# A change to a kernel

A Trainium2 kernel in Tile for eight cores. Each change is traced through the code before it is run; then its result is given, and at the end why.

## The inputs

From the reference program:

~~~python
kernel_name = 'mk_adj_seq_d1_adj_r2_ac45ef'
_drawn_inputs = setup_float32
def setup_float32(seed: int=0):
    np.random.seed(seed)
    _w = jnp.asarray
    def _rec_inputs():
        import jax
        import jax.numpy as jnp
        _gk = jax.random.key(0)
        x = -0.0005207 + 1.001 * jax.random.normal(jax.random.fold_in(_gk, 1), (8, 2048, 128), jnp.float32)
        _w = (1.0 + jnp.arange(2048, dtype=jnp.float32)) ** (-0.5)
        _w = _w / _w.mean()
        _pij = jnp.clip(0.000976562 * _w[:, None] * _w[None, :], 0.0, 1.0)
        _a = jax.random.uniform(jax.random.fold_in(_gk, 2), (8, 2048, 2048)) < _pij
        _a = jnp.logical_or(_a, jnp.eye(2048, dtype=bool))
        _af = _a.astype(jnp.float32)
        _af = _af * jax.random.uniform(jax.random.fold_in(_gk, 3), (8, 2048, 2048), jnp.float32, 0.05, 1)
        adj = _af
        return (x, adj)
    x, adj = _rec_inputs()
    def _L0_gnn_setup():
        import jax, jax.numpy as jnp
        import numpy as np
        ALPHA = 0.2
        key = jax.random.key(0)
        ks = jax.random.split(key, 6)
        B, N, F_IN, F_OUT = (4, 2048, 128, 128)
        return {'input': jax.random.normal(ks[0], (B, N, F_IN), dtype=jnp.float32), 'adj': jax.random.uniform(ks[1], (B, N, N), dtype=jnp.float32), 'W': jax.random.normal(ks[2], (F_IN, F_OUT), dtype=jnp.float32) * (np.sqrt(2.0) / np.sqrt(F_IN)), 'a1': jax.random.normal(ks[3], (F_OUT, 1), dtype=jnp.float32) * 0.1, 'a2': jax.random.normal(ks[4], (F_OUT, 1), dtype=jnp.float32) * 0.1, 'bias': jax.random.normal(ks[5], (N, F_OUT), dtype=jnp.float32) * 0.02}
    _L0_gnn_all = _L0_gnn_setup()
    _L0_gnn_in = {k: v for k, v in _L0_gnn_all.items() if k in ('W', 'a1', 'a2', 'bias')}
    del _L0_gnn_all
    return {'x': x, 'adj': adj, 'L0_gnn_W': _L0_gnn_in['W'], 'L0_gnn_a1': _L0_gnn_in['a1'], 'L0_gnn_a2': _L0_gnn_in['a2'], 'L0_gnn_bias': _L0_gnn_in['bias']}
def setup_float32(seed=0):
    import zlib
    import numpy as np
    out = dict(_drawn_inputs(seed))
    spreads = {}
    factors = {'L0_gnn_a1': 3.197, 'L0_gnn_a2': 2.793, 'L0_gnn_bias': 2.837}
    for name, (base, spread) in spreads.items():
        noise = np.random.default_rng([zlib.crc32(name.encode()), seed]).standard_normal(out[name].shape)
        drawn = base * np.exp(spread * noise) if base else spread * noise
        out[name] = jnp.asarray(drawn.astype(out[name].dtype))
    for name, factor in factors.items():
        out[name] = (out[name] * factor).astype(out[name].dtype)
    return out
def setup_inputs():
    return {k: jnp.asarray(v).astype(jnp.bfloat16) for k, v in setup_float32(0).items()}
~~~

## The kernel

This version passes the check below.

~~~python
from contextlib import ExitStack
from concourse import mybir, bass
from concourse.masks import make_identity
from concourse.replica_groups import get_cc_xor_peer_info
B, N, F = 8, 2048, 128
P = 128
NT = N // P
NC, CW = 4, 512
BF = mybir.dt.bfloat16
FH = mybir.dt.float16
F32 = mybir.dt.float32
ACT = mybir.ActivationFunctionType
ALU = mybir.AluOpType
AX = mybir.AxisListType
ET = mybir.EngineType
SW = 256
SLAB = "RRTTTTTT"
ADD = "DPDMMPMPMMPMPMDP"
XHAT = "ADAADADDDDDDDDDD"
ORDER = ("u0 u1 u3 u4 u7 p0 u2 u5 p1 p2 u6 u9 r0 p3 r1 r2 p4 u8 u13 r3 p5 u10 r4 p6 u15 r5 p7 u11 p8 u12 p9 r6 r7 p10 r8 "
         "p11 p12 r9 u14 p13 c0 r10 r11 p14 r12 r13 p15 r14")
POOL = "a1 a1 m3 m4 a5 m6 a5 m9 a7 m8 a7 a10 a10 m11 a12 a12 m13 a15 a15"
GATE = {4: 1, 5: 5, 6: 8, 7: 11}
UBUFS = 7
def input_shard_spec():
    return {
        "x": (("core_a", "core_b", "hbm"), None, None),
        "adj": (("core_a", "core_b", "hbm"), None, None),
    }
def kernel(tc, ins, outs):
    nc = tc.nc
    x, adj = ins["x"], ins["adj"]
    W, a1, a2, bias = ins["L0_gnn_W"], ins["L0_gnn_a1"], ins["L0_gnn_a2"], ins["L0_gnn_bias"]
    out = outs[0]
    with ExitStack() as stack:
        cpool = stack.enter_context(tc.sbuf_pool(name="const", bufs=1))
        epool = stack.enter_context(tc.sbuf_pool(name="ework", bufs=UBUFS))
        wpool = stack.enter_context(tc.sbuf_pool(name="work", bufs=3))
        spool = stack.enter_context(tc.sbuf_pool(name="small", bufs=4))
        yps = stack.enter_context(tc.psum_pool(name="yps", bufs=1))
        aps = stack.enter_context(tc.psum_pool(name="aps", bufs=2))
        xT = cpool.tile([P, N], BF, name="xT")
        xj = cpool.tile([P, NT, F], BF, name="xj")
        Wsb = cpool.tile([P, F], BF, name="Wsb")
        a12 = cpool.tile([P, 2], BF, name="a12")
        bi = cpool.tile([P, NT, F], BF, name="bi")
        adj_v = adj[0].rearrange("(t p) j -> p t j", p=P)
        slabs = [cpool.tile([P, NT * SW], BF, name=f"adj{k}") for k in range(N // SW)]
        def load_slab(k):
            if SLAB[k] == "R":
                return [nc.sync.dma_start(out=slabs[k][:].rearrange("p (t w) -> p t w", w=SW), in_=adj_v[:, :, SW * k:SW * (k + 1)])]
            return [nc.sync.dma_start_transpose(out=slabs[k][:, N * h:N * h + N], in_=adj[0][:, SW * k + P * h:SW * k + P * h + P])
                    for h in range(2)]
        nc.sync.dma_start(out=Wsb[:], in_=W[:, :])
        nc.sync.dma_start_transpose(out=xT[:], in_=x[0])
        nc.scalar.dma_start(out=a12[:, 0:1], in_=a1[:, :])
        nc.scalar.dma_start(out=a12[:, 1:2], in_=a2[:, :])
        ident = cpool.tile([P, P], BF, name="ident")
        make_identity(nc, ident[:])
        f08 = cpool.tile([P, N], FH, name="f08")
        f02 = cpool.tile([P, N], FH, name="f02")
        f2 = cpool.tile([P, NT], F32, name="f2")
        f2n = cpool.tile([P, NT], F32, name="f2n")
        wz = cpool.tile([P, 512], BF, name="wz")
        Z = cpool.tile([P, NT], F32, name="Z")
        wact = cpool.tile([P, 1], F32, name="wact")
        WT = cpool.tile([P, F], BF, name="WT")
        wsp = cpool.tile([P, 2, 2], BF, name="wsp")
        yT = cpool.tile([P, N], BF, name="yT")
        every = cpool.tile([P, B, NT * F], BF, name="every")
        sync_on = lambda d, m: tc.add_manual_dep(
            d.ins, m.ins.name, mybir.DependencyInfo(mybir.DependencyClass.Sync, mybir.DependencyReason.DATA), reason="pace the loads")
        with tc.manual_schedule(engines={ET.PE, ET.DVE, ET.Activation, ET.Pool, ET.SP}):
            for k in range(N // SW):
                if k not in GATE:
                    load_slab(k)
            nc.vector.memset(wz[:], 0.0)
            nc.scalar.activation(out=wact[:], in_=wz[:, 0:1], func=ACT.Exp)
            warm = aps.tile([P, 512], F32, name="warm", tag="aT")
            def warm_mm(n, w=512):
                for _ in range(n):
                    nc.tensor.matmul(warm[:, 0:w], lhsT=wz[:, 0:P], rhs=wz[:, 0:w], start=True, stop=True)
            warm_mm(4)
            wt_ps = yps.tile([P, F], BF, name="wt_ps", tag="y0")
            nc.tensor.transpose(wt_ps[:], Wsb[:], ident[:])
            warm_mm(1)
            nc.vector.tensor_copy(out=WT[:], in_=wt_ps[:])
            wa_ps = yps.tile([P, 2], F32, name="wa_ps", tag="y1")
            nc.tensor.matmul(wa_ps[:], lhsT=WT[:], rhs=a12[:], start=True, stop=True)
            warm_mm(4)
            nc.vector.tensor_copy(out=wsp[:, :, 0], in_=wa_ps[:])
            nc.vector.tensor_tensor(out=wsp[:, :, 1], in0=wa_ps[:], in1=wsp[:, :, 0], op=ALU.subtract)
            f2_ps = aps.tile([P, NT, 2], F32, name="f2_ps", tag="aT")
            f1_ps = [yps.tile([P, 512], F32, name=f"f1_{c}", tag=f"y{(c + 2) % 4}") for c in range(4)]
            for c in range(4):
                for h in range(2):
                    nc.tensor.matmul(f1_ps[c][:], lhsT=wsp[:, 0, h:h + 1].to_broadcast([P, P]), rhs=xT[:, 512 * c:512 * c + 512],
                                     start=(h == 0), stop=(h == 1))
                if c == 1:
                    for jt in range(NT):
                        nc.tensor.matmul(f2_ps[:, jt, :], lhsT=xT[:, P * jt:P * jt + P], rhs=wsp[:, 1, :], start=True, stop=True)
            def evac(eng, dst, c, scale):
                if eng is nc.vector:
                    eng.tensor_scalar(out=dst[:, 512 * c:512 * c + 512], in0=f1_ps[c][:], scalar1=scale, scalar2=None, op0=ALU.mult)
                else:
                    eng.activation(out=dst[:, 512 * c:512 * c + 512], in_=f1_ps[c][:], func=ACT.Copy, scale=scale)
            evac(nc.vector, f08, 0, 0.8)
            evac(nc.scalar, f08, 1, 0.8)
            nc.vector.tensor_reduce(out=f2[:], in_=f2_ps[:], axis=AX.X, op=ALU.add)
            nc.vector.tensor_scalar(out=f2n[:], in0=f2[:], scalar1=-0.8, scalar2=None, op0=ALU.mult)
            evac(nc.vector, f08, 2, 0.8)
            evac(nc.scalar, f08, 3, 0.8)
            for c in range(4):
                evac(nc.scalar, f02, c, 0.2)
            xj_ps = aps.tile([P, NT, F], BF, name="xj_ps", tag="aT")
            for jt in range(NT):
                nc.tensor.transpose(xj_ps[:, jt, :], xT[:, P * jt:P * jt + P], ident[:])
            nc.scalar.copy(out=xj[:], in_=xj_ps[:])
            us, ss, aTs, Pts, xhs, halves = {}, {}, {}, {}, {}, {}
            def st_u(jt):
                u = us[jt] = epool.tile([P, N], FH, name="u")
                nc.vector.tensor_scalar(out=u[:], in0=f08[:], scalar1=f2n[:, jt:jt + 1], scalar2=f2[:, jt:jt + 1],
                                        op0=ALU.max, op1=ALU.add)
                if ADD[jt] == "D":
                    nc.vector.tensor_tensor(out=u[:], in0=u[:], in1=f02[:], op=ALU.add)
            def st_a(jt):
                h = halves[jt] = halves.get(jt, -1) + 1
                sl = slice(1024 * h, 1024 * h + 1024)
                nc.gpsimd.tensor_tensor(out=us[jt][:, sl], in0=us[jt][:, sl], in1=f02[:, sl], op=ALU.add)
            def st_dma(jt):
                nc.gpsimd.dma_start(out=us[jt][:], in_=f02[:], accum_op=ALU.add)
            def st_t(jt):
                k, o = P * jt // SW, P * jt % SW
                if SLAB[k] == "T":
                    aTs[jt] = slabs[k][:, N * (jt % 2):N * (jt % 2) + N]
                    return
                aT = aps.tile([P, N], BF, name="aT", tag="aT")
                for t in range(NT):
                    nc.tensor.transpose(aT[:, t * P:(t + 1) * P], slabs[k][:, SW * t + o:SW * t + o + P], ident[:])
                aTs[jt] = aT[:]
            def st_m(jt):
                s = ss[jt] = wpool.tile([P, N], FH, name="s")
                m = nc.vector.tensor_tensor(out=s[:], in0=aTs[jt], in1=us[jt][:], op=ALU.mult)
                for k, after in GATE.items():
                    if after == jt:
                        for d in load_slab(k):
                            sync_on(d, m)
                if jt == max(GATE.values()):
                    d = nc.sync.dma_start(out=bi[:].rearrange("p (c k) f -> p c (k f)", c=4),
                                          in_=bias[:, :].rearrange("(c p k) f -> p c (k f)", c=4, k=4))
                    sync_on(d, m)
            def st_e(jt):
                Pt = Pts[jt] = wpool.tile([P, N], BF, name="Pt", bufs=4)
                nc.scalar.activation(out=Pt[:], in_=ss[jt][:], func=ACT.Exp, accum_out=Z[:, jt:jt + 1])
            def st_r(jt):
                rz = spool.tile([P, 1], F32, name="rz")
                nc.vector.reciprocal(out=rz[:], in_=Z[:, jt:jt + 1])
                xh = xhs[jt] = spool.tile([P, F], BF, name="xh")
                if XHAT[jt] == "D":
                    nc.vector.tensor_scalar(out=xh[:], in0=xj[:, jt, :], scalar1=rz[:], scalar2=None, op0=ALU.mult)
                else:
                    nc.scalar.activation(out=xh[:], in_=xj[:, jt, :], func=ACT.Copy, scale=rz[:])
            y = [yps.tile([P, 512], F32, name=f"y{c}", tag=f"y{c}") for c in range(4)]
            def st_y(jt):
                for c in range(4):
                    nc.tensor.matmul(y[c][:], lhsT=xhs[jt][:], rhs=Pts[jt][:, 512 * c:512 * c + 512],
                                     start=(jt == 0), stop=(jt == NT - 1))
            pool_order = POOL.split()
            cc = None
            st_t(0)
            for tok in ORDER.split():
                op, k = tok[0], int(tok[1:])
                if op == "u":
                    st_u(k)
                elif op == "p":
                    if k + 1 < NT:
                        st_t(k + 1)
                    st_m(k)
                    st_e(k)
                elif op == "c":
                    assert not pool_order
                    cc = stack.enter_context(tc.collective(replica_groups=[list(range(8))], shared_outs=[every[:]], sems=2 * NC))
                else:
                    st_r(k)
                    st_y(k)
                while pool_order and int(pool_order[0][1:]) in us:
                    pt = pool_order.pop(0)
                    if pt[0] == "a":
                        st_a(int(pt[1:]))
                    else:
                        st_dma(int(pt[1:]))
            o_ps = [aps.tile([P, 2, 512], F32, name=f"o_ps{h}", tag="aT") for h in range(2)]
            for c in range(4):
                o = o_ps[c // 2][:, c % 2, :]
                nc.tensor.matmul(o, lhsT=ident[:], rhs=bi[:, 4 * c:4 * c + 4, :], start=True, stop=False, skip_group_check=True)
                for k in range(4):
                    nc.tensor.matmul(o[:, k * P:(k + 1) * P], lhsT=xT[:, 512 * c + k:512 * c + 512:4], rhs=ident[:],
                                     start=False, stop=False, skip_group_check=True)
            st_r(NT - 1)
            st_y(NT - 1)
            def copy(c, dst, src):
                if c % 2 == 0:
                    nc.scalar.copy(out=dst, in_=src)
                else:
                    nc.vector.tensor_copy(out=dst, in_=src)
            def rows(c):
                o = o_ps[c // 2][:, c % 2, :]
                for k in range(4):
                    nc.tensor.matmul(o[:, k * P:(k + 1) * P], lhsT=yT[:, 512 * c + k:512 * c + 512:4], rhs=Wsb[:],
                                     start=False, stop=(k == 3), skip_group_check=True)
            for c in range(2):
                copy(c, yT[:, 512 * c:512 * c + 512], y[c][:])
            for c in range(4):
                rows(c)
                if c < 2:
                    copy(c, yT[:, 512 * (c + 2):512 * (c + 2) + 512], y[c + 2][:])
                copy(c, every[:, 0, 512 * c:512 * c + 512], o_ps[c // 2][:, c % 2, :])
        out_v = out.rearrange("b (c p k) f -> p c b (k f)", c=4, k=4)
        for arm in tc.SwitchCoreId([ET.Pool, ET.SP], n=128):
            rank = arm.logical % 8
            info = {r: get_cc_xor_peer_info(arm.logical - rank + r, r) for r in range(1, 8)}
            near = [r for r in range(1, 8) if bin(info[r].peer_dma_mask).count("1") == 16]
            far = [r for r in range(1, 8) if r not in near]
            if rank:
                to = info[rank]
                for c in range(NC):
                    sl = slice(CW * c, CW * c + CW)
                    cc.remote_dma(every[:, rank, sl], every[:, 0, sl], remote_sem=cc.sems[c + (NC if rank in far else 0)],
                                  pid=to.peer_pid, routing_id=to.peer_routing_id, dma_engine_mask=to.peer_dma_mask)
            else:
                assert near == [1, 2, 3]
                cc.wait_entry_barrier(synchronizes=[])
                nc.sync.dma_start(out=out_v[:, :, 0, :], in_=every[:, 0, :].rearrange("p (c w) -> p c w", c=4))
                for g, (lo, hi) in enumerate([(1, 4), (4, 8)]):
                    n = sum(bin(info[r].peer_dma_mask).count("1") for r in range(lo, hi))
                    for c in range(NC):
                        sl = slice(CW * c, CW * c + CW)
                        cc.wait_inc(cc.sems[NC * g + c], n, acquire=[every[:, lo:hi, sl]])
                        nc.sync.dma_start(out=out_v[:, c, lo:hi, :], in_=every[:, lo:hi, sl])
~~~

## The check

Each version is built for the chip and then run in the instruction-level simulator with its race detector on. The run must end, and the outputs must be finite and agree with the reference within bounds. A version can fail by a data race, a semaphore race, a deadlock, NaN or inf, wrong values, a read of memory that it has not written, or a refusal by the build. The simulator fills memory that was never written with NaN and refuses most reads of bytes that still belong to an earlier tile. Tile gives a tile its slot at its first write; tiles of one tag take their slots in the order in which the code first writes them, while other ready work may be reordered; a deadlock over slots is found when the kernel is built.

## Change 1, to the kernel above

~~~diff
--- before.py
+++ after.py
@@ -13,20 +13,62 @@
 ALU = mybir.AluOpType
 AX = mybir.AxisListType
 ET = mybir.EngineType
-SW = 256
-SLAB = "RRTTTTTT"
-ADD = "DPDMMPMPMMPMPMDP"
-XHAT = "ADAADADDDDDDDDDD"
-ORDER = ("u0 u1 u3 u4 u7 p0 u2 u5 p1 p2 u6 u9 r0 p3 r1 r2 p4 u8 u13 r3 p5 u10 r4 p6 u15 r5 p7 u11 p8 u12 p9 r6 r7 p10 r8 "
-         "p11 p12 r9 u14 p13 c0 r10 r11 p14 r12 r13 p15 r14")
-POOL = "a1 a1 m3 m4 a5 m6 a5 m9 a7 m8 a7 a10 a10 m11 a12 a12 m13 a15 a15"
-GATE = {4: 1, 5: 5, 6: 8, 7: 11}
+KIND = "TRTTRTTTTTTTTTTT"
+ADD = "DPMPPMPMPDPMPPDP"
+XHAT = "ADAAAAADDDADDDDD"
+ORDER = ("u0 u3 t1 u2 u1 p0 p1 u5 u8 t4 r0 u4 u6 p2 p3 p4 u7 r1 u13 r2 r3 p5 u10 r4 p6 u11 p7 r5 p8 u9 u12 r6 p9 r7 r8 "
+         "p10 p11 r9 u15 p12 r10 p13 u14 p14 r11 r12 p15 r13 r14 r15")
+POOL = "a1 a1 a3 m2 a3 a4 a4 m5 a8 a6 a6 m7 a8 a10 m11 a10 a13 a12 a12 a13 a15 a15"
+GATE = [-1, -1, -1, -1, -1, 0, 2, 2, 5, 5, 7, 7, 8, 8, 11]
+BIAS_AFTER = 8
 UBUFS = 7
+Z_LO, Z_HI, F_MAX = 1e-25, 1e25, 200.0
 def input_shard_spec():
     return {
         "x": (("core_a", "core_b", "hbm"), None, None),
         "adj": (("core_a", "core_b", "hbm"), None, None),
     }
+def safe_y(nc, epool, wpool, spool, yps, ops, adj_sb, KIND, col, block, xT, xj, wsp, f2, ident, take_y):
+    H = N // 2
+    f1 = [epool.tile([P, H], F32, name=f"f1f{h}", tag="u") for h in range(2)]
+    for c in range(4):
+        ps = yps.tile([P, 512], F32, name="f1g", tag=f"y{c}")
+        for h in range(2):
+            nc.tensor.matmul(ps[:], lhsT=wsp[:, 0, h:h + 1].to_broadcast([P, P]), rhs=xT[:, 512 * c:512 * c + 512],
+                             start=(h == 0), stop=(h == 1))
+        nc.vector.tensor_copy(out=f1[c // 2][:, 512 * (c % 2):512 * (c % 2) + 512], in_=ps[:])
+    y = [yps.tile([P, 512], F32, name=f"yf{c}", tag=f"y{c}") for c in range(4)]
+    for jt in range(NT):
+        j = col[jt]
+        m = spool.tile([P, 4], F32, name="m")
+        z = spool.tile([P, 4], F32, name="zf")
+        s, Pt = [], wpool.tile([P, N], BF, name="Pf", tag="Pt", bufs=4)
+        for h in range(2):
+            e = epool.tile([P, H], F32, name="ef", tag="u")
+            nc.vector.tensor_scalar(out=e[:], in0=f1[h][:], scalar1=f2[:, j:j + 1], scalar2=None, op0=ALU.add)
+            nc.vector.scalar_tensor_tensor(out=e[:], in0=e[:], scalar=0.2, in1=e[:], op0=ALU.mult, op1=ALU.max)
+            if KIND[jt] == "T":
+                a = adj_sb[jt][:, H * h:H * h + H]
+            else:
+                ps = ops.tile([P, H], BF, name="aTf", tag="o3")
+                for t in range(8):
+                    nc.tensor.transpose(ps[:, t * P:(t + 1) * P], block(jt, 8 * h + t), ident[:])
+                a = ps[:]
+            nc.vector.tensor_tensor(out=e[:], in0=a, in1=e[:], op=ALU.mult)
+            nc.vector.tensor_reduce(out=m[:, h:h + 1], in_=e[:], axis=AX.X, op=ALU.max)
+            s.append(e)
+        nc.vector.tensor_tensor(out=m[:, 2:3], in0=m[:, 0:1], in1=m[:, 1:2], op=ALU.max)
+        nc.vector.tensor_scalar(out=m[:, 3:4], in0=m[:, 2:3], scalar1=-1.0, scalar2=None, op0=ALU.mult)
+        for h in range(2):
+            nc.scalar.activation(out=Pt[:, H * h:H * h + H], in_=s[h][:], func=ACT.Exp, bias=m[:, 3:4], accum_out=z[:, h:h + 1])
+        nc.vector.tensor_tensor(out=z[:, 2:3], in0=z[:, 0:1], in1=z[:, 1:2], op=ALU.add)
+        nc.vector.reciprocal(out=z[:, 3:4], in_=z[:, 2:3])
+        xh = spool.tile([P, F], BF, name="xf", tag="xh")
+        nc.vector.tensor_scalar(out=xh[:], in0=xj[:, j, :], scalar1=z[:, 3:4], scalar2=None, op0=ALU.mult)
+        for c in range(4):
+            nc.tensor.matmul(y[c][:], lhsT=xh[:], rhs=Pt[:, 512 * c:512 * c + 512], start=(jt == 0), stop=(jt == NT - 1))
+    for c in range(4):
+        take_y(c, y)
 def kernel(tc, ins, outs):
     nc = tc.nc
     x, adj = ins["x"], ins["adj"]
@@ -38,28 +80,43 @@
         wpool = stack.enter_context(tc.sbuf_pool(name="work", bufs=3))
         spool = stack.enter_context(tc.sbuf_pool(name="small", bufs=4))
         yps = stack.enter_context(tc.psum_pool(name="yps", bufs=1))
-        aps = stack.enter_context(tc.psum_pool(name="aps", bufs=2))
+        psum = stack.enter_context(ExitStack())
+        aps = psum.enter_context(tc.psum_pool(name="aps", bufs=2))
         xT = cpool.tile([P, N], BF, name="xT")
         xj = cpool.tile([P, NT, F], BF, name="xj")
         Wsb = cpool.tile([P, F], BF, name="Wsb")
         a12 = cpool.tile([P, 2], BF, name="a12")
         bi = cpool.tile([P, NT, F], BF, name="bi")
         adj_v = adj[0].rearrange("(t p) j -> p t j", p=P)
-        slabs = [cpool.tile([P, NT * SW], BF, name=f"adj{k}") for k in range(N // SW)]
-        def load_slab(k):
-            if SLAB[k] == "R":
-                return [nc.sync.dma_start(out=slabs[k][:].rearrange("p (t w) -> p t w", w=SW), in_=adj_v[:, :, SW * k:SW * (k + 1)])]
-            return [nc.sync.dma_start_transpose(out=slabs[k][:, N * h:N * h + N], in_=adj[0][:, SW * k + P * h:SW * k + P * h + P])
-                    for h in range(2)]
+        loads, col = [], {}
+        for k in range(NT):
+            last = next((l for l in reversed(loads) if l[0] == "R"), None)
+            if KIND[k] == "R" and last is not None and len(last[1]) == 1:
+                last[1].append(k)
+                continue
+            loads.append((KIND[k], [k], sum(1 if l[0] == "T" else 2 for l in loads)))
+        adj_sb = {}
+        for i, (kind, tiles, c0) in enumerate(loads):
+            tl = cpool.tile([P, N * len(tiles)], BF, name=f"adj{i}")
+            for h, k in enumerate(tiles):
+                adj_sb[k], col[k] = tl, c0 + h
+        def load(i):
+            kind, tiles, c0 = loads[i]
+            src = adj[0][:, P * c0:P * (c0 + len(tiles))]
+            dst = adj_sb[tiles[0]]
+            if kind == "T":
+                return nc.sync.dma_start_transpose(out=dst[:], in_=src)
+            return nc.sync.dma_start(out=dst[:].rearrange("p (t w) -> p t w", t=NT), in_=src.rearrange("(t p) j -> p t j", p=P))
         nc.sync.dma_start(out=Wsb[:], in_=W[:, :])
         nc.sync.dma_start_transpose(out=xT[:], in_=x[0])
         nc.scalar.dma_start(out=a12[:, 0:1], in_=a1[:, :])
-        nc.scalar.dma_start(out=a12[:, 1:2], in_=a2[:, :])
+        nc.gpsimd.dma_start(out=a12[:, 1:2], in_=a2[:, :])
         ident = cpool.tile([P, P], BF, name="ident")
         make_identity(nc, ident[:])
         f08 = cpool.tile([P, N], FH, name="f08")
         f02 = cpool.tile([P, N], FH, name="f02")
-        f2 = cpool.tile([P, NT], F32, name="f2")
+        f12 = cpool.tile([P, NT, 2], F32, name="f12")
+        f2 = f12[:, :, 1]
         f2n = cpool.tile([P, NT], F32, name="f2n")
         wz = cpool.tile([P, 512], BF, name="wz")
         Z = cpool.tile([P, NT], F32, name="Z")
@@ -67,13 +124,15 @@
         WT = cpool.tile([P, F], BF, name="WT")
         wsp = cpool.tile([P, 2, 2], BF, name="wsp")
         yT = cpool.tile([P, N], BF, name="yT")
+        ones = cpool.tile([P, 1], BF, name="ones")
+        flg = cpool.tile([1, 1], mybir.dt.int32, name="flg")
         every = cpool.tile([P, B, NT * F], BF, name="every")
         sync_on = lambda d, m: tc.add_manual_dep(
             d.ins, m.ins.name, mybir.DependencyInfo(mybir.DependencyClass.Sync, mybir.DependencyReason.DATA), reason="pace the loads")
         with tc.manual_schedule(engines={ET.PE, ET.DVE, ET.Activation, ET.Pool, ET.SP}):
-            for k in range(N // SW):
-                if k not in GATE:
-                    load_slab(k)
+            for i in range(len(loads)):
+                if GATE[i] < 0:
+                    load(i)
             nc.vector.memset(wz[:], 0.0)
             nc.scalar.activation(out=wact[:], in_=wz[:, 0:1], func=ACT.Exp)
             warm = aps.tile([P, 512], F32, name="warm", tag="aT")
@@ -83,14 +142,14 @@
             warm_mm(4)
             wt_ps = yps.tile([P, F], BF, name="wt_ps", tag="y0")
             nc.tensor.transpose(wt_ps[:], Wsb[:], ident[:])
-            warm_mm(1)
+            warm_mm(2)
             nc.vector.tensor_copy(out=WT[:], in_=wt_ps[:])
             wa_ps = yps.tile([P, 2], F32, name="wa_ps", tag="y1")
             nc.tensor.matmul(wa_ps[:], lhsT=WT[:], rhs=a12[:], start=True, stop=True)
             warm_mm(4)
             nc.vector.tensor_copy(out=wsp[:, :, 0], in_=wa_ps[:])
             nc.vector.tensor_tensor(out=wsp[:, :, 1], in0=wa_ps[:], in1=wsp[:, :, 0], op=ALU.subtract)
-            f2_ps = aps.tile([P, NT, 2], F32, name="f2_ps", tag="aT")
+            f2_ps = aps.tile([P, NT, 2, 2], F32, name="f2_ps", tag="aT")
             f1_ps = [yps.tile([P, 512], F32, name=f"f1_{c}", tag=f"y{(c + 2) % 4}") for c in range(4)]
             for c in range(4):
                 for h in range(2):
@@ -98,7 +157,7 @@
                                      start=(h == 0), stop=(h == 1))
                 if c == 1:
                     for jt in range(NT):
-                        nc.tensor.matmul(f2_ps[:, jt, :], lhsT=xT[:, P * jt:P * jt + P], rhs=wsp[:, 1, :], start=True, stop=True)
+                        nc.tensor.matmul(f2_ps[:, jt], lhsT=xT[:, P * jt:P * jt + P], rhs=wsp[:], start=True, stop=True)
             def evac(eng, dst, c, scale):
                 if eng is nc.vector:
                     eng.tensor_scalar(out=dst[:, 512 * c:512 * c + 512], in0=f1_ps[c][:], scalar1=scale, scalar2=None, op0=ALU.mult)
@@ -106,20 +165,31 @@
                     eng.activation(out=dst[:, 512 * c:512 * c + 512], in_=f1_ps[c][:], func=ACT.Copy, scale=scale)
             evac(nc.vector, f08, 0, 0.8)
             evac(nc.scalar, f08, 1, 0.8)
-            nc.vector.tensor_reduce(out=f2[:], in_=f2_ps[:], axis=AX.X, op=ALU.add)
-            nc.vector.tensor_scalar(out=f2n[:], in0=f2[:], scalar1=-0.8, scalar2=None, op0=ALU.mult)
+            nc.vector.tensor_reduce(out=f12[:], in_=f2_ps[:], axis=AX.X, op=ALU.add)
+            nc.vector.tensor_scalar(out=f2n[:], in0=f2, scalar1=-0.8, scalar2=None, op0=ALU.mult)
             evac(nc.vector, f08, 2, 0.8)
             evac(nc.scalar, f08, 3, 0.8)
             for c in range(4):
                 evac(nc.scalar, f02, c, 0.2)
-            xj_ps = aps.tile([P, NT, F], BF, name="xj_ps", tag="aT")
-            for jt in range(NT):
-                nc.tensor.transpose(xj_ps[:, jt, :], xT[:, P * jt:P * jt + P], ident[:])
-            nc.scalar.copy(out=xj[:], in_=xj_ps[:])
+            bad = cpool.tile([P, 3 * NT], BF, name="bad")
+            lim = cpool.tile([P, 3 * NT], F32, name="lim")
+            def flag(lo, hi, sl, src):
+                nc.vector.tensor_scalar(out=lim[:, sl], in0=src, scalar1=hi, scalar2=lo, op0=ALU.min, op1=ALU.max)
+                nc.vector.tensor_tensor(out=bad[:, sl], in0=lim[:, sl], in1=src, op=ALU.not_equal)
+            nc.gpsimd.memset(ones[:], 1.0)
+            flag(-F_MAX, F_MAX, slice(NT, 3 * NT), f12[:].rearrange("p t a -> p (t a)"))
+            xj_ps = [yps.tile([P, 8, F], BF, name=f"xj_ps{h}", tag=f"y{h + 2}") for h in range(2)]
+            def st_x():
+                for h in range(2):
+                    for jt in range(8):
+                        o = P * (8 * h + jt)
+                        nc.tensor.transpose(xj_ps[h][:, jt, :], xT[:, o:o + P], ident[:])
+                    nc.scalar.copy(out=xj[:, 8 * h:8 * h + 8, :], in_=xj_ps[h][:])
             us, ss, aTs, Pts, xhs, halves = {}, {}, {}, {}, {}, {}
             def st_u(jt):
-                u = us[jt] = epool.tile([P, N], FH, name="u")
-                nc.vector.tensor_scalar(out=u[:], in0=f08[:], scalar1=f2n[:, jt:jt + 1], scalar2=f2[:, jt:jt + 1],
+                c = col[jt]
+                u = us[jt] = epool.tile([P, N], FH, name="u", tag="u")
+                nc.vector.tensor_scalar(out=u[:], in0=f08[:], scalar1=f2n[:, c:c + 1], scalar2=f2[:, c:c + 1],
                                         op0=ALU.max, op1=ALU.add)
                 if ADD[jt] == "D":
                     nc.vector.tensor_tensor(out=u[:], in0=u[:], in1=f02[:], op=ALU.add)
@@ -129,111 +199,129 @@
                 nc.gpsimd.tensor_tensor(out=us[jt][:, sl], in0=us[jt][:, sl], in1=f02[:, sl], op=ALU.add)
             def st_dma(jt):
                 nc.gpsimd.dma_start(out=us[jt][:], in_=f02[:], accum_op=ALU.add)
+            def block(jt, t):
+                _, tiles, c0 = next(l for l in loads if jt in l[1])
+                o = P * (len(tiles) * t + col[jt] - c0)
+                return adj_sb[jt][:, o:o + P]
             def st_t(jt):
-                k, o = P * jt // SW, P * jt % SW
-                if SLAB[k] == "T":
-                    aTs[jt] = slabs[k][:, N * (jt % 2):N * (jt % 2) + N]
-                    return
-                aT = aps.tile([P, N], BF, name="aT", tag="aT")
-                for t in range(NT):
-                    nc.tensor.transpose(aT[:, t * P:(t + 1) * P], slabs[k][:, SW * t + o:SW * t + o + P], ident[:])
-                aTs[jt] = aT[:]
+                if KIND[jt] == "T":
+                    aTs[jt] = adj_sb[jt][:]
+                elif jt not in aTs:
+                    aT = aps.tile([P, N], BF, name="aT", tag="aT")
+                    for t in range(NT):
+                        nc.tensor.transpose(aT[:, t * P:(t + 1) * P], block(jt, t), ident[:])
+                    aTs[jt] = aT[:]
             def st_m(jt):
                 s = ss[jt] = wpool.tile([P, N], FH, name="s")
                 m = nc.vector.tensor_tensor(out=s[:], in0=aTs[jt], in1=us[jt][:], op=ALU.mult)
-                for k, after in GATE.items():
+                for i, after in enumerate(GATE):
                     if after == jt:
-                        for d in load_slab(k):
-                            sync_on(d, m)
-                if jt == max(GATE.values()):
+                        sync_on(load(i), m)
+                if jt == BIAS_AFTER:
                     d = nc.sync.dma_start(out=bi[:].rearrange("p (c k) f -> p c (k f)", c=4),
                                           in_=bias[:, :].rearrange("(c p k) f -> p c (k f)", c=4, k=4))
                     sync_on(d, m)
             def st_e(jt):
-                Pt = Pts[jt] = wpool.tile([P, N], BF, name="Pt", bufs=4)
+                Pt = Pts[jt] = wpool.tile([P, N], BF, name="Pt", tag="Pt", bufs=4)
                 nc.scalar.activation(out=Pt[:], in_=ss[jt][:], func=ACT.Exp, accum_out=Z[:, jt:jt + 1])
             def st_r(jt):
                 rz = spool.tile([P, 1], F32, name="rz")
                 nc.vector.reciprocal(out=rz[:], in_=Z[:, jt:jt + 1])
-                xh = xhs[jt] = spool.tile([P, F], BF, name="xh")
+                xh = xhs[jt] = spool.tile([P, F], BF, name="xh", tag="xh")
                 if XHAT[jt] == "D":
-                    nc.vector.tensor_scalar(out=xh[:], in0=xj[:, jt, :], scalar1=rz[:], scalar2=None, op0=ALU.mult)
+                    nc.vector.tensor_scalar(out=xh[:], in0=xj[:, col[jt], :], scalar1=rz[:], scalar2=None, op0=ALU.mult)
                 else:
-                    nc.scalar.activation(out=xh[:], in_=xj[:, jt, :], func=ACT.Copy, scale=rz[:])
-            y = [yps.tile([P, 512], F32, name=f"y{c}", tag=f"y{c}") for c in range(4)]
+                    nc.scalar.activation(out=xh[:], in_=xj[:, col[jt], :], func=ACT.Copy, scale=rz[:])
+            y = []
             def st_y(jt):
                 for c in range(4):
                     nc.tensor.matmul(y[c][:], lhsT=xhs[jt][:], rhs=Pts[jt][:, 512 * c:512 * c + 512],
                                      start=(jt == 0), stop=(jt == NT - 1))
             pool_order = POOL.split()
             cc = None
-            st_t(0)
             for tok in ORDER.split():
                 op, k = tok[0], int(tok[1:])
+                if op == "r" and k == NT - 1:
+                    break
                 if op == "u":
                     st_u(k)
+                elif op == "t":
+                    st_t(k)
                 elif op == "p":
-                    if k + 1 < NT:
-                        st_t(k + 1)
+                    st_t(k)
                     st_m(k)
                     st_e(k)
-                elif op == "c":
-                    assert not pool_order
-                    cc = stack.enter_context(tc.collective(replica_groups=[list(range(8))], shared_outs=[every[:]], sems=2 * NC))
+                    if k == 0:
+                        st_x()
+                        y += [yps.tile([P, 512], F32, name=f"y{c}", tag=f"y{c}") for c in range(4)]
                 else:
                     st_r(k)
                     st_y(k)
                 while pool_order and int(pool_order[0][1:]) in us:
                     pt = pool_order.pop(0)
-                    if pt[0] == "a":
-                        st_a(int(pt[1:]))
+                    (st_a if pt[0] == "a" else st_dma)(int(pt[1:]))
+                if cc is None and not pool_order and tok == "p15":
+                    cc = stack.enter_context(tc.collective(replica_groups=[list(range(8))], shared_outs=[every[:]], sems=6))
+            psum.close()
+            with tc.psum_pool(name="ops", bufs=1) as ops:
+                o_ps = {}
+                def start_rows(c):
+                    o = o_ps[c] = ops.tile([P, 512], F32, name=f"o{c}", tag=f"o{c}")
+                    nc.tensor.matmul(o[:], lhsT=ident[:], rhs=bi[:, 4 * c:4 * c + 4, :], start=True, stop=False, skip_group_check=True)
+                    for k in range(4):
+                        nc.tensor.matmul(o[:, k * P:(k + 1) * P], lhsT=xT[:, 512 * c + k:512 * c + 512:4], rhs=ident[:],
+                                         start=False, stop=False, skip_group_check=True)
+                def rows(c):
+                    for k in range(4):
+                        nc.tensor.matmul(o_ps[c][:, k * P:(k + 1) * P], lhsT=yT[:, 512 * c + k:512 * c + 512:4], rhs=Wsb[:],
+                                         start=False, stop=(k == 3), skip_group_check=True)
+                def copy(c, dst, src):
+                    if c % 2 == 0:
+                        nc.scalar.copy(out=dst, in_=src)
                     else:
-                        st_dma(int(pt[1:]))
-            o_ps = [aps.tile([P, 2, 512], F32, name=f"o_ps{h}", tag="aT") for h in range(2)]
-            for c in range(4):
-                o = o_ps[c // 2][:, c % 2, :]
-                nc.tensor.matmul(o, lhsT=ident[:], rhs=bi[:, 4 * c:4 * c + 4, :], start=True, stop=False, skip_group_check=True)
-                for k in range(4):
-                    nc.tensor.matmul(o[:, k * P:(k + 1) * P], lhsT=xT[:, 512 * c + k:512 * c + 512:4], rhs=ident[:],
-                                     start=False, stop=False, skip_group_check=True)
-            st_r(NT - 1)
-            st_y(NT - 1)
-            def copy(c, dst, src):
-                if c % 2 == 0:
-                    nc.scalar.copy(out=dst, in_=src)
-                else:
-                    nc.vector.tensor_copy(out=dst, in_=src)
-            def rows(c):
-                o = o_ps[c // 2][:, c % 2, :]
-                for k in range(4):
-                    nc.tensor.matmul(o[:, k * P:(k + 1) * P], lhsT=yT[:, 512 * c + k:512 * c + 512:4], rhs=Wsb[:],
-                                     start=False, stop=(k == 3), skip_group_check=True)
-            for c in range(2):
-                copy(c, yT[:, 512 * c:512 * c + 512], y[c][:])
-            for c in range(4):
-                rows(c)
-                if c < 2:
-                    copy(c, yT[:, 512 * (c + 2):512 * (c + 2) + 512], y[c + 2][:])
-                copy(c, every[:, 0, 512 * c:512 * c + 512], o_ps[c // 2][:, c % 2, :])
+                        nc.vector.tensor_copy(out=dst, in_=src)
+                def take_y(c, y):
+                    copy(c, yT[:, 512 * c:512 * c + 512], y[c][:])
+                for c in range(3):
+                    start_rows(c)
+                st_r(NT - 1)
+                flag(Z_LO, Z_HI, slice(0, NT), Z[:])
+                st_y(NT - 1)
+                fl = ops.tile([1, 3 * NT], F32, name="fl", tag="o3")
+                nc.tensor.matmul(fl[:], lhsT=ones[:], rhs=bad[:], start=True, stop=True)
+                take_y(0, y)
+                take_y(1, y)
+                nc.vector.tensor_reduce(out=flg[:], in_=fl[:], axis=AX.X, op=ALU.add)
+                take_y(2, y)
+                take_y(3, y)
+                unsafe = nc.values_load(flg[0:1, 0:1], engines=[ET.PE, ET.DVE, ET.Activation], min_val=0, max_val=P * 3 * NT)
+                with tc.If(unsafe > 0):
+                    safe_y(nc, epool, wpool, spool, yps, ops, adj_sb, KIND, col, block, xT, xj, wsp, f2, ident, take_y)
+                start_rows(3)
+                for c in range(4):
+                    rows(c)
+                    copy(c, every[:, 0, 512 * c:512 * c + 512], o_ps[c][:])
         out_v = out.rearrange("b (c p k) f -> p c b (k f)", c=4, k=4)
+        pieces = [((1,), 0, 4), ((4, 5), 0, 4), ((2, 3), 0, 2), ((6, 7), 0, 2), ((2, 3), 2, 4), ((6, 7), 2, 4)]
         for arm in tc.SwitchCoreId([ET.Pool, ET.SP], n=128):
             rank = arm.logical % 8
             info = {r: get_cc_xor_peer_info(arm.logical - rank + r, r) for r in range(1, 8)}
-            near = [r for r in range(1, 8) if bin(info[r].peer_dma_mask).count("1") == 16]
-            far = [r for r in range(1, 8) if r not in near]
             if rank:
                 to = info[rank]
                 for c in range(NC):
                     sl = slice(CW * c, CW * c + CW)
-                    cc.remote_dma(every[:, rank, sl], every[:, 0, sl], remote_sem=cc.sems[c + (NC if rank in far else 0)],
+                    sem = next(cc.sems[i] for i, (who, lo, hi) in enumerate(pieces) if rank in who and lo <= c < hi)
+                    cc.remote_dma(every[:, rank, sl], every[:, 0, sl], remote_sem=sem,
                                   pid=to.peer_pid, routing_id=to.peer_routing_id, dma_engine_mask=to.peer_dma_mask)
             else:
-                assert near == [1, 2, 3]
                 cc.wait_entry_barrier(synchronizes=[])
-                nc.sync.dma_start(out=out_v[:, :, 0, :], in_=every[:, 0, :].rearrange("p (c w) -> p c w", c=4))
-                for g, (lo, hi) in enumerate([(1, 4), (4, 8)]):
-                    n = sum(bin(info[r].peer_dma_mask).count("1") for r in range(lo, hi))
-                    for c in range(NC):
-                        sl = slice(CW * c, CW * c + CW)
-                        cc.wait_inc(cc.sems[NC * g + c], n, acquire=[every[:, lo:hi, sl]])
-                        nc.sync.dma_start(out=out_v[:, c, lo:hi, :], in_=every[:, lo:hi, sl])
+                def write(who, lo, hi):
+                    for b in who:
+                        nc.sync.dma_start(out=out_v[:, lo:hi, b, :],
+                                          in_=every[:, b, CW * lo:CW * hi].rearrange("p (c w) -> p c w", c=hi - lo))
+                write((0,), 0, 2)
+                write((0,), 2, 4)
+                for i, (who, lo, hi) in enumerate(pieces):
+                    n = (hi - lo) * sum(bin(info[r].peer_dma_mask).count("1") for r in who)
+                    cc.wait_inc(cc.sems[i], n, acquire=[every[:, who[0]:who[-1] + 1, CW * lo:CW * hi]])
+                    write(who, lo, hi)
~~~

### Trace

1. Hunks in order.
   - New constants KIND, ADD, XHAT, ORDER, POOL, GATE (now a list), BIAS_AFTER and the limits.
   - New function `safe_y`, using tags "u", "Pt", "xh", y0..y3, o3.
   - `aps` moves into its own ExitStack.
   - Slabs become 15 loads with a column map `col`; `a2` moves to the Pool queue.
   - `f12` replaces `f2`; `ones`, `flg`, `bad` and `lim` are new.
   - `f2_ps` gains a dimension, and `xj_ps` becomes two one-bank tiles on y2 and y3.
   - `st_t` becomes explicit, and the collective opens at p15 with 6 semaphores.
   - Pool `ops` replaces `aps` for the tail; a flag is loaded to registers and guards a `tc.If`.
   - The gather is regrouped into six `pieces`.

2. Does the load map cover every column once? KIND has T at 0, R at 1, T at 2 and 3, R at 4, then T up to 15. k=0 gives c0=0. k=1 has no earlier R, so c0=1. k=2 counts 1+2=3, and k=3 counts 4. k=4 appends to the R load, so col[4]=2. k=5 counts 1+2+1+1=5, and col[k]=k onward. This is a permutation. There are 15 loads and GATE has 15 entries. Load 1 is 256 columns wide: `block` gives `P*(2*t + col - c0)`, which matches a `(t w)` layout with w=256. A T load turns [2048,128] into [128,2048], the size of the tile.

3. Is each gated load issued before its reader? Load 5 (tile 6) follows m0; loads 6 and 7 (tiles 7, 8) follow m2; loads 8 and 9 follow m5; 10 and 11 follow m7; 12 and 13 follow m8; load 14 (tile 15) follows m11. Each is traced before its p. The bias goes out after m8, ahead of `start_rows`. The gates make SP wait only for earlier multiplies, so no cycle arises from them.

4. Do the Pool adds precede the multiplies? After u1: a1 a1 a3 m2 a3. After u4: a4 a4 m5 a8. After u6: a6 a6. After u7: m7 a8. After u10: a10. After u11: m11 a10 a13. After u12: a12 a12 a13. After u15: a15 a15. Tile 1 is complete before p1, 2, 3 and 4 before p2, 5 before p5, 6 before p6, 8 before p8, 10 and 11 before p10, 12 and 13 before p12. ADD marks exactly 2, 5, 7, 11 as M and 0, 9, 14 as D, agreeing with POOL.

5. Slots of "u", seven. Write order is 0,3,2,1,5,8,4,6,7,13,10,11,9,12,15,14. The eighth (u6) reuses u0, freed by p0; u7 reuses u1 after p1; u13 and u10 reuse u2 and u3; u11 reuses u4 after p4; u9 reuses u5 after p5; u12, u15, u14 reuse u6, u7, u8, all consumed. Every release lies earlier in the text. "Pt" has four: at e4 the live ones are 1,2,3,4, as r0 already consumed 0; at e14 they are 11..14. No slot waits on a later instruction.

6. PSUM in the main part: yps has 4 banks, aps has 2 slots of 4 KiB, 8 banks in all. Tag y2 carries f1_0, xj_ps0, y2; y3 carries f1_1, xj_ps1, y3. Can st_x block? Its transposes wait for the f08 and f02 evacuations of chunks 0 and 1, which are issued on ACT before e0. `nc.scalar.copy(out=xj[:, 8 * h:8 * h + 8, :]` follows e0 on ACT and precedes r0. The `y` tiles are first written at r0, after `y +=`. In aps, warm, f2_ps, aT(1) and aT(4) fill two slots in turn, each predecessor finished.

7. Is `f12` right? `rhs=wsp[:]` is indexed [which vector, hi/lo], so `f2_ps[:, jt]` is [P,2,2] and the X reduction adds hi and lo. `f2 = f12[:, :, 1]` is the a2 part. The other column serves only the range check. Tile 4's scalar uses col 2, matching `xj[:, col[jt], :]`.

8. Tail PSUM: `ops` has o0..o3, one bank each, after aps closes; with yps again 8. o3 goes to `fl`, then `aTf` (1024 bf16 = 2 KiB), then `start_rows(3)`. `fl` is read by the reduce before the If. Banks o0..o2 stay open across the If, each with one start=True over all 512 columns; as the Trainium skill states, clearing covers only the bank written, so work in y and o3 cannot disturb them.

9. Are the flag bytes written? `bad[:, NT:3*NT]` comes early from f12, and `bad[:, 0:NT]` after Z's last column, since `st_r(NT - 1)` follows e15. `ones` is set by Pool. `fl` is [1,48], wholly written. `flg` is int32, from a reduction of at most 6144, a 4-byte output of small whole numbers. Whether the builder takes int32 as an add-reduction output is not shown. One risk remains here, not a visible fault.

10. Is the branch taken? f1 has spread near 5, far below 200. Absent edges give exp(0)=1, so Z is around 2000 at least, while edges could raise it to perhaps 1e10 or more, still under 1e25. The flag is 0. The code inside uses only PE, DVE and ACT, the three engines in `engines=[...]`. Its operands are legal: one PSUM input per vector instruction, and each matmul within a bank. f1 takes two "u" slots, and e two per trip, of seven. `yT` is written before the If on either path.

11. Gather. Rank 1 sends four chunks on sem 0; 4 and 5 on sem 1; 2 and 3 use sem 2 for c<2 and sem 4 after; 6 and 7 use 3 and 5. `n = (hi - lo) * sum(...)` is the full count of every increment on that semaphore, so chunks sharing it cannot satisfy the wait early. The acquired slices are contiguous: 1:2, 4:6, 2:4, 6:8. After the waits, `write` covers each b and chunk once: 0 locally, then 1, 4, 5, 2, 3, 6, 7. The local write depends on the tracked copies into `every[:, 0]`.

12. Opening the collective: pool_order is empty by u15, so the test at "p15" succeeds, and the loop breaks only at r15. Closing `psum` after the collective was entered is out of nesting order for the outer stack, but aps is the newest tile pool. Builder limits on that, and on an If within a manual schedule, are not shown.

13. SBUF: adjacency still totals 64 KiB and additions are under 1 KiB per partition. The total, near 180 KiB, is well inside 208.

14. Forecast: no race, stale read or cycle found. The riskiest new access is the shared-semaphore gather, closed by `n = (hi - lo) * sum(...)`. The residual doubt is a build refusal around the int32 reduce or the If. A pass is expected.

Verdict before the run: it passes the check (chance of passing: 77 in 100).

### Result

The version was refused by the build.

~~~text
ValueError: Not accumulating in float32! This might be a precision bug. Fix or silence `with nc.allow_low_precision(reason=...):`
~~~

## Trying a fix

Step 9 raised this doubt: `flg` is int32, yet `nc.vector.tensor_reduce(out=flg[:], ..., op=ALU.add)` accumulates into it, hence "Not accumulating in float32!". The other add-reduction writes float32 `f12`. The sum needs a float32 tile, then a converting copy into `flg`, since `values_load` wants an integer.

~~~diff
--- before.py
+++ after.py
@@ -127,4 +127,5 @@
         ones = cpool.tile([P, 1], BF, name="ones")
         flg = cpool.tile([1, 1], mybir.dt.int32, name="flg")
+        flf = cpool.tile([1, 1], F32, name="flf")
         every = cpool.tile([P, B, NT * F], BF, name="every")
         sync_on = lambda d, m: tc.add_manual_dep(
@@ -292,5 +293,6 @@
                 take_y(0, y)
                 take_y(1, y)
-                nc.vector.tensor_reduce(out=flg[:], in_=fl[:], axis=AX.X, op=ALU.add)
+                nc.vector.tensor_reduce(out=flf[:], in_=fl[:], axis=AX.X, op=ALU.add)
+                nc.vector.tensor_copy(out=flg[:], in_=flf[:])
                 take_y(2, y)
                 take_y(3, y)
~~~

The sum is now float32, and the copy converts a whole number of at most 6144, which float32 holds exactly, to int32. Both run on the Vector engine with a tracked dependency, and `flf` adds only a few bytes per partition. The refusal may have hidden a second one at `values_load`, at `tc.If` within the manual schedule, or at the pool closed after the collective opens. A pass is likelier than not. Chance of passing: 77 in 100.

The patched version passed the check.

The patch cures the fault for the check: the sum is float32, the copy carries it into `flg`, and nothing of the change is given up. The pass clears the feared refusals at `values_load`, `tc.If` and the closed pool, but the patched version was not run on a chip. The try's "since `values_load` wants an integer" is not shown; the printed lines show only that `flg` is int32. No other printed reduction needs mending.

## Why change 1 failed

The rule comes from the message: the builder wants an add-reduction to accumulate in float32, unless the line is put under `nc.allow_low_precision(reason=...)`, which the message offers as the way to silence it. Before the change the kernel's one add-reduction wrote `f2`, which was F32, and no flag was counted. By the Trainium skill's VectorE page, fp32 compute is exact for integers below 2^24, so the objection is to the dtype and not to the value.

On a chip. The build refuses this version, so no program exists and nothing reaches a chip.

The trace in hindsight. Step 9 reached the line and wrote "Whether the builder takes int32 as an add-reduction output is not shown", then left the point as "not a visible fault". It rested on the output being 4 bytes wide and the numbers small, which speaks to value and layout and not to the builder's dtype check.

The printed code gave the contrast: `f12` is F32, as was the earlier `f2`. A refusal by the build was listed among the ways to fail, so the one add-reduction in the diff that does not write float32 was the place to rank first. The patched version passed with that dtype mended, so the step's other operands there did not stand in the way.

Step 6 puts the `f08` and `f02` evacuations of chunks 0 and 1 all on ACT, but `evac(nc.vector, f08, 0, 0.8)` runs chunk 0 of `f08` on VectorE. That evacuation is also issued before the first multiply, so the step's conclusion that `st_x` cannot block still holds. The loads, Pool order and semaphore counts in steps 2 to 4 and 11 recount correctly, and step 14's doubt named the right line but weighed it too low.

To carry over. When a change adds an add-reduction, check the output dtype against the builder's float32 accumulation check, separately from whether the value is exact. An int32 sum was refused here even though it could not exceed 6144; summing in float32 and then copying to int32 passed.
